# A change to a kernel

A Trainium2 kernel in raw Bass. Each change is traced through the code before it is run; then its result is given, and at the end why.

## The inputs

The reference program's inputs, by name, type and shape:

~~~text
x: float32 [2, 512, 128]
ctx_1024: float32 [2, 32, 128]
mask_BxS2_bf1: bool [2, 32]
g_xattn: float32 [1]
g_ffn: float32 [1]
L0_xattn_ln_x_g: float32 [128]
L0_xattn_ln_x_b: float32 [128]
L0_xattn_ln_l_g: float32 [128]
L0_xattn_ln_l_b: float32 [128]
L0_xattn_qn_g: float32 [64]
L0_xattn_kn_g: float32 [64]
L0_xattn_Wq: float32 [128, 1024]
L0_xattn_Wkv: float32 [128, 2048]
L0_xattn_Wout: float32 [1024, 128]
L0_xattn_bout: float32 [128]
L0_ffn_kernel_router_DE: float32 [128, 8]
L0_ffn_kernel_gating_EDF: float32 [8, 128, 256]
L0_ffn_kernel_up_EDF: float32 [8, 128, 256]
L0_ffn_kernel_down_EFD: float32 [8, 256, 128]
~~~

## The kernel

This version passes the check below. Parts that the changes do not touch are left out, as marked.

~~~python
from contextlib import ExitStack
import concourse.bass as bass
from concourse import mybir
P = 128
F32 = mybir.dt.float32
F32R = mybir.dt.float32r
F16 = mybir.dt.float16
BF16 = mybir.dt.bfloat16
U8 = mybir.dt.uint8
ALU = mybir.AluOpType
ACT = mybir.ActivationFunctionType
AX_X = mybir.AxisListType.X
LN_EPS = 1e-5
RMS_EPS = 1e-8
V_SCALE = 32.0
MASKED = 1e30
def flamingo_gated_block(nc, x, ctx_in, mask, g_xattn, g_ffn, ln_x_g, ln_x_b, ln_l_g, ln_l_b, qn_g, kn_g,
                         Wq, Wkv, Wout, bout, router, w_gate, w_up, w_down, out):
    B, N, D = x.shape
    C = ctx_in.shape[1]
    DH = qn_g.shape[0]
    INNER = Wq.shape[1]
    H = INNER // DH
    HG = 4
    NG = H // HG
    GC = HG * DH
    QT = N // P
    T = B * QT
    KEYS = N + C
    UNIT = QT * HG
    UNITS = B * NG
    ITEMS = UNITS * UNIT
    PER = B * UNIT
    KSTEPS = HG + 1
    TILES = QT + 1
    E, _, F = w_gate.shape
    FC = F // P
    W3 = 3 * GC
    with ExitStack() as ctx:
        def sb(name, shape, dt):
            return ctx.enter_context(nc.sbuf_tensor(name, shape, dt))
        def ps(name, shape, dt):
            return ctx.enter_context(nc.psum_tensor(name, shape, dt))
        def sem(name):
            return ctx.enter_context(nc.semaphore(name))
        scores = [ps(f"scores{k}", [P, 1024], F32) for k in range(2)]
        turned = ps("turned", [P, 512], F32)
        attn_o = ps("attn_o", [P, 512], F32)
        proj_qk = ps("proj_qk", [P, 512], F32)
        proj_v = ps("proj_v", [P, 512], F32)
        x_sb = sb("x_sb", [P, T, D], F32)
        ctx_sb = sb("ctx_sb", [B * C, D], F32)
        gains = sb("gains", [P, 4], F32)
        head_gains = sb("head_gains", [P, 2, DH], F32)
# ... lines 55 to 58 left out
        mask_u8 = sb("mask_u8", [1, B * C], U8)
# ... lines 60 to 83 left out
        LNW = B * N + (B - 1) * C + P
        lnT_hi = sb("lnT_hi", [P, LNW], F32R)
        lnT_lo = sb("lnT_lo", [P, LNW], F32R)
        squares = [sb(f"squares{k}", [P, 512], F32) for k in range(2)]
# ... lines 88 to 101 left out
        NM, SUMS, RAW, SPLIT = 4, 4, 4, 4
# ... lines 103 to 128 left out
        x_in, ctx_inn, gains_in = sem("x_in"), sem("ctx_inn"), sem("gains_in")
# ... lines 130 to 133 left out
        head_gain_ok = sem("head_gain_ok")
        whi_ok, wlo_ok = sem("whi_ok"), sem("wlo_ok")
        bn_ok, var_ok, lnl_ok, lne_ok, newton = sem("bn_ok"), sem("var_ok"), sem("lnl_ok"), sem("lne_ok"), sem("newton")
        z_ok, zT_ok, lnT_ok, lnhi_ok, lnlo_ok = sem("z_ok"), sem("zT_ok"), sem("lnT_ok"), sem("lnhi_ok"), sem("lnlo_ok")
        qk_mm, sq_ok, ss_ok, ms_ok, rl_ok, re_ok = (sem(n) for n in
                                                   ("qk_mm", "sq_ok", "ss_ok", "ms_ok", "rl_ok", "re_ok"))
        rms_step, norm_ok, gain_ok, qkhi_ok, qklo_ok = (sem(n) for n in
                                                        ("rms_step", "norm_ok", "gain_ok", "qkhi_ok", "qklo_ok"))
        qkT_ok, qkst_ok, v_mm, vhi_ok, vlo_ok = (sem(n) for n in ("qkT_ok", "qkst_ok", "v_mm", "vhi_ok", "vlo_ok"))
# ... lines 143 to 156 left out
        def need(eng, s, i, per, c):
            if isinstance(i, int):
                if per * i + c > 0:
                    eng.wait_ge(s, per * i + c)
            else:
                eng.wait_ge(s, i * per + max(c, 1))
        FIRST = 9
        QK_SLOT = [-7, -4, -1, 2, 5]
        V_SLOT = [2, 5, 8, 11, 14]
        T_SLOT = [s + 7 for s in QK_SLOT]
        def is_item(i, n):
            return not isinstance(i, int) or 0 <= PER * i + n < ITEMS
        def units_at(i, n):
            for u, s in ((n // UNIT + 1, n % UNIT), (n // UNIT + 2, n % UNIT - UNIT)):
                if s >= QK_SLOT[0] and (not isinstance(i, int) or 0 <= B * i + u < UNITS):
                    yield u, s
        def tiles_at(i, n, slots, lag):
            for u, s in units_at(i, n):
                for t, at in enumerate(slots):
                    if at + lag == s:
                        yield u, t, TILES * u + t
        def run_slots(eng, slot):
            for n in range(QK_SLOT[0] - UNIT, FIRST):
                slot(0, n)
            with eng.Fori(0, NG - 1) as i:
                for n in range(FIRST, FIRST + PER):
                    slot(i, n)
            for n in range(FIRST, PER + 8):
                slot(NG - 1, n)
        def rows_cols(t):
            return (C, GC) if t == 0 else (P, 0)
        def steps_of(i, n):
            k = KSTEPS * (n // HG) + n % HG
            if n % HG == 0 and is_item(i, n - 1):
                yield k - 1, True
            if is_item(i, n):
                yield k, False
        KP = KSTEPS * PER // HG
        TP = TILES * B
        GP = PER // HG
        CH_B0A, CH_CTX, CH_B0B, CH_B1A, CH_B1B, CH_2A, CH_2B = range(7)
        CHAIN_ROWS = [P, B * C, P, P, P, P, P]
        CHAIN_COLS = [QT, 1, QT, QT, QT, QT, QT]
        XPER = 2 * B * FC
        XFIRST = 6
        XSLOTS = E * B * FC
        def is_slot(i, n):
            return not isinstance(i, int) or 0 <= XPER * i + n < XSLOTS
        def run_expert_slots(eng, slot):
            for n in range(-2, XFIRST):
                slot(0, n)
            with eng.Fori(0, E // 2 - 1) as i:
                for n in range(XFIRST, XFIRST + XPER):
                    slot(i, n)
            for n in range(XFIRST, XPER + 4):
                slot(E // 2 - 1, n)
        def expert_of(n):
            return n // 4, (n % 4) // FC, n % FC
        block = ctx.enter_context(nc.Block())
        @block.sync
        def _(sp):
            x_v = x.rearrange("b (t p) d -> p (b t) d", p=P)
            sp.dma_start(x_sb[:, 0:QT, :], x_v[:, 0:QT, :]).then_inc(x_in, 16)
            wq_v = Wq.rearrange("d (g c) -> d g c", g=NG)
            wkv_v = Wkv.rearrange("d (k g c) -> d k g c", k=2, g=NG)
            w_v = wqkv[:, :].rearrange("p (g k c) -> p g k c", g=NG, k=3)
            sp.dma_start(w_v[:, 0, 0, :], wq_v[:, 0, :]).then_inc(w0_in, 16)
            sp.dma_start(w_v[:, 0, 1:3, :], wkv_v[:, :, 0, :]).then_inc(w0_in, 16)
            sp.dma_start(x_sb[:, QT:T, :], x_v[:, QT:T, :]).then_inc(x_in2, 16)
            sp.dma_start(w_v[:, 1:NG, 0, :], wq_v[:, 1:NG, :]).then_inc(w_in, 16)
            sp.dma_start(w_v[:, 1:NG, 1, :], wkv_v[:, 0, 1:NG, :]).then_inc(w_in, 16)
            sp.dma_start(w_v[:, 1:NG, 2, :], wkv_v[:, 1, 1:NG, :]).then_inc(w_in, 16)
            sp.dma_start(bout_b[:, :], bout.partition_broadcast(P)).then_inc(rest_in, 16)
            sp.dma_start(wr[:, :], router).then_inc(rest_in, 16)
            sp.dma_start(wout[:, :, :], Wout.rearrange("(c p) d -> p c d", p=P)).then_inc(rest_in, 16)
            sp.dma_start(wg[:, :].rearrange("p (e f) -> p e f", e=E), w_gate.rearrange("e d f -> d e f")).then_inc(moe_in, 16)
            sp.dma_start(wu[:, :].rearrange("p (e f) -> p e f", e=E), w_up.rearrange("e d f -> d e f")).then_inc(moe_in, 16)
            sp.dma_start(wd[:, :].rearrange("p (e c d) -> p e c d", e=E, c=FC),
                         w_down.rearrange("e (c p) d -> p e c d", p=P)).then_inc(moe_in, 16)
            def slot(i, n):
                for u, t, tau in tiles_at(i, n, V_SLOT, 1):
                    if t == 0:
                        if isinstance(i, int):
                            need(sp, vlo_ok, i, TP, tau + 1)
                        else:
                            need(sp, o_ok, i, GP, QT * (u - 1))
                        for h in range(HG):
                            sp.dma_start(
                                v_bd[u % B][C * h:C * (h + 1), :, DH * h:DH * (h + 1)],
                                v_ctx[u % B][:, h, :, :]).then_inc(vbd_ok, 16)
                for u, t, tau in tiles_at(i, n, T_SLOT, 1):
                    if t == TILES - 1:
                        need(sp, qkst_ok, i, TP, tau + 1)
                        sp.dma_start(k_sw[u % B][0:DH, :, :], k_st[u % B][DH:P, :, :]).then_inc(ksw_ok, 16)
                        sp.dma_start(k_sw[u % B][DH:P, :, :], k_st[u % B][0:DH, :, :]).then_inc(ksw_ok, 16)
            sp.wait_ge(const_ok, 1)
            run_slots(sp, slot)
            out_v = out.rearrange("b (t p) d -> p (b t) d", p=P)
            for half in range(B):
                sp.wait_ge(y_ok, (E - 1) * B * QT + (half + 1) * QT)
                sp.dma_start(out_v[:, half * QT:(half + 1) * QT, :], x1[:, half * QT:(half + 1) * QT, :]).then_inc(out_ok, 16)
            sp.wait_ge(out_ok, 16 * B)
        @block.gpsimd
        def _(pool):
            nc.gpsimd.memset(ident[:, :], 0.0).then_inc(const_z, 1)
            nc.gpsimd.memset(ones_row[:, :], 1.0)
            for e in range(E):
                nc.gpsimd.memset(falling[:, e:e + 1], float(E - e))
            pool.wait_ge(const_z, 1)
            nc.gpsimd.affine_select(out=ident[:, :], in_=ident[:, :], compare_op=ALU.not_equal, fill=1.0, base=0,
                                    pattern=[[-1, P]], channel_multiplier=1).then_inc(ident_h_ok, 1)
            for part in (lnT_hi, lnT_lo):
                nc.gpsimd.memset(part[:, B * (N + C):LNW].bitcast(F32), 0.0)
            for k in range(2):
                nc.gpsimd.memset(qk_hl[k][:, :, :, :], 0.0)
            for k in range(B):
                last = nc.gpsimd.memset(v_bd[k][:, :, :], 0.0)
            last.then_inc(const_ok, 1)
            for g in range(NG):
                pool.wait_ge(whi_ok, g + 1)
                cols = slice(g * W3, (g + 1) * W3)
                nc.gpsimd.tensor_tensor(wqkv_lo[:, cols], wqkv[:, cols], wqkv_hi[:, cols].bitcast(F32),
                                        ALU.subtract).then_inc(wlo_ok, 1)
                if g == 0:
                    pool.wait_ge(head_gain_ok, 1)
            def slot(i, n):
                for u, t, tau in tiles_at(i, n, QK_SLOT, 3):
                    if t:
                        need(pool, norm_ok, i, TP, tau + 1)
                        q = qk[tau % 2][:, 0:GC].rearrange("p (h d) -> p h d", d=DH)
                        nc.gpsimd.tensor_tensor(q, q, head_gain[:, :].unsqueeze(1).broadcast_to([P, HG, DH]),
                                                ALU.mult).then_inc(gain_ok, 1)
                for u, t, tau in tiles_at(i, n, QK_SLOT, 5):
                    rows, c0 = rows_cols(t)
                    need(pool, qkhi_ok, i, TP, tau + 1)
                    hl = qk_hl[tau % 2]
                    nc.gpsimd.tensor_tensor(
                        hl[0:rows, c0 // DH:8, 1, :], qk[tau % 2][0:rows, c0:512].rearrange("p (h d) -> p h d", d=DH),
                        hl[0:rows, c0 // DH:8, 0, :], ALU.subtract).then_inc(qklo_ok, 1)
                for k, is_ctx in steps_of(i, n - 3):
                    w = P if is_ctx else 512
                    need(pool, phi_ok, i, KP, k + 1)
                    need(pool, pv_ok, i, KP, k + 1 - SPLIT)
                    nc.gpsimd.tensor_tensor(p_lo[k % SPLIT][:, 0:w], p_raw[k % RAW][:, 0:w], p_hi[k % SPLIT][:, 0:w],
                                            ALU.subtract).then_inc(plo_ok, 1)
            run_slots(pool, slot)
            def expert_slot(i, n):
                e, half, c = expert_of(n + 2)
                if (n + 2) % 4 == 0 and is_slot(i, n + 2):
                    need(pool, wsp_hi, i, 4, 2 * e + 2)
                    need(pool, u_mm, i, XPER, 4 * (e - 1))
                    for k, w in enumerate((wg, wu)):
                        nc.gpsimd.tensor_tensor(wgu_lo[e % 2][:, k * F:(k + 1) * F], w[:, bass.ds(i * (2 * F) + e * F, F)],
                                                wgu_hi[e % 2][:, k * F:(k + 1) * F].bitcast(F32),
                                                ALU.subtract).then_inc(wsp_lo, 1)
            run_expert_slots(pool, expert_slot)
        @block.scalar
        def _(act):
            act.dma_start(gates[:, 0:1], g_xattn.partition_broadcast(P)).then_inc(gates_in, 16)
            act.dma_start(gates[:, 1:2], g_ffn.partition_broadcast(P)).then_inc(gates_in, 16)
            act.dma_start(ctx_sb[:, :], ctx_in.rearrange("b c d -> (b c) d")).then_inc(ctx_inn, 16)
            for k, g in enumerate((ln_l_g, ln_l_b, ln_x_g, ln_x_b)):
                act.dma_start(gains[:, k:k + 1], g.unsqueeze(1)).then_inc(gains_in, 16)
            act.dma_start(head_gains[:, 0, :], qn_g.partition_broadcast(P)).then_inc(gains_in, 16)
            act.dma_start(head_gains[:, 1, :], kn_g.partition_broadcast(P)).then_inc(gains_in, 16)
            act.dma_start(mask_u8[:, :], mask.rearrange("b c -> (b c)").unsqueeze(0)).then_inc(gains_in, 16)
            act.wait_ge(gates_in, 32)
            nc.scalar.activation(gates_t[:, :], gates[:, :], ACT.Tanh).then_inc(gate_ok, 1)
            nc.scalar.preload_act_table_set("natural_log_exp_and_others")
            def rsqrt_start(c):
                r, n = CHAIN_ROWS[c], CHAIN_COLS[c]
                act.wait_ge(var_ok, c + 1)
                nc.scalar.activation(ln_l[0:r, c, 0:n], ln_v[0:r, c, 0:n], ACT.Ln).then_inc(lnl_ok, 1)
                act.wait_ge(lnl_ok, c + 1)
                nc.scalar.activation(ln_e[0:r, c, 0:n], ln_l[0:r, c, 0:n], ACT.Exp, scale=-0.5).then_inc(lne_ok, 1)
            def weights_hi(g):
                act.wait_ge(w0_in if g == 0 else w_in, 32 if g == 0 else 48)
                nc.scalar.copy(wqkv_hi[:, g * W3:(g + 1) * W3], wqkv[:, g * W3:(g + 1) * W3]).then_inc(whi_ok, 1)
            rsqrt_start(CH_B0A)
            rsqrt_start(CH_CTX)
            weights_hi(0)
            rsqrt_start(CH_B0B)
            rsqrt_start(CH_B1A)
            act.wait_ge(gains_in, 16 * 7)
            def with_gain(k, bank, cols, g):
                act.wait_ge(zT_ok, k + 1)
                w = cols.stop - cols.start
                nc.scalar.activation(lnT[:, cols], bank[:, 0:w], ACT.Identity, scale=gains[:, g:g + 1],
                                     bias=gains[:, g + 1:g + 2]).then_inc(lnT_ok, 1)
            with_gain(0, turned, slice(B * N, B * N + B * C), 2)
            with_gain(1, proj_qk, slice(0, N), 0)
            rsqrt_start(CH_B1B)
            weights_hi(1)
            with_gain(2, proj_v, slice(N, B * N), 0)
            weights_hi(2)
            weights_hi(3)
            def raw(i, k, w):
                need(act, pT_ok, i, KP, k + 1)
                need(act, plo_ok, i, KP, k + 1 - RAW)
                nc.scalar.copy(p_raw[k % RAW][:, 0:w], turned[:, 0:w]).then_inc(raw_ok, 1)
            def slot(i, n):
                rms = list(tiles_at(i, n, QK_SLOT, 2))
                m = n - 1
                if is_item(i, m):
                    g = m // HG
                    need(act, max_ok, i, PER, m + 1)
                    need(act, pT_ok, i, KP, KSTEPS * (g - 1))
                    need(act, o_ok, i, GP, g - SUMS + 1)
                    nc.scalar.activation(probs[g % 2][:, m % HG, :], scores[m % 2][:, 0:KEYS], ACT.Exp,
                                         bias=neg_max[:, m % NM:m % NM + 1],
                                         accum_out=sums[:, g % SUMS, m % HG:m % HG + 1]).then_inc(exp_ok, 1)
                for u, t, tau in rms:
                    rows, c0 = rows_cols(t)
                    need(act, ms_ok, i, TP, tau + 1)
                    nc.scalar.activation(rms_l[0:rows, tau % 2, c0 // DH:8], meansq[0:rows, tau % 2, c0 // DH:8],
                                         ACT.Ln).then_inc(rl_ok, 1)
                for u, t, tau in rms:
                    rows, c0 = rows_cols(t)
                    need(act, rl_ok, i, TP, tau + 1)
                    nc.scalar.activation(rms_e[0:rows, tau % 2, c0 // DH:8], rms_l[0:rows, tau % 2, c0 // DH:8],
                                         ACT.Exp, scale=-0.5).then_inc(re_ok, 1)
                steps = list(steps_of(i, n - 2))
                if steps and steps[0][1]:
                    raw(i, steps[0][0], P)
                for u, t, tau in tiles_at(i, n, V_SLOT, 0):
                    rows, _ = rows_cols(t)
                    need(act, v_mm, i, TP, tau + 1)
                    if t == 0:
                        need(act, vbd_ok, i, 16 * HG * B, 16 * HG * (u - 1))
                        o = v_ctx[u % B][:, :, 0, :]
                        p = proj_v[0:C, 0:GC].rearrange("p (h d) -> p h d", d=DH)
                    else:
                        need(act, pv_ok, i, KP, KSTEPS * QT * (u - 1) - 1)
                        o = v_hl[u % B][:, 0, t - 1, :]
                        p = proj_v[:, 0:GC]
                    nc.scalar.activation(o, p, ACT.Copy, scale=V_SCALE).then_inc(vhi_ok, 1)
                for u, t, tau in tiles_at(i, n, QK_SLOT, 1):
                    rows, c0 = rows_cols(t)
                    need(act, qk_mm, i, TP, tau + 1)
                    need(act, ss_ok, i, TP, tau - 1)
                    nc.scalar.activation(squares[tau % 2][0:rows, c0:512], proj_qk[0:rows, c0:512],
                                         ACT.Square).then_inc(sq_ok, 1)
                for u, t, tau in tiles_at(i, n, T_SLOT, 1):
                    need(act, qkT_ok, i, TP, tau + 1)
                    need(act, s_ok, i, PER, UNIT * (u - 1))
                    tr = proj_v[:, :].bitcast(F16)
                    if t == 0:
                        nc.scalar.copy(k_st[u % B][:, :, N:KEYS],
                                       tr[:, 512:1024].rearrange("p (h c) -> p h c", c=P)[:, :, 0:C]).then_inc(qkst_ok, 1)
                    else:
                        cols = slice((t - 1) * P, t * P)
                        nc.scalar.copy(q_st[u % B][:, :, cols], tr[:, 0:512].rearrange("p (h c) -> p h c", c=P))
                        nc.scalar.copy(k_st[u % B][:, :, cols],
                                       tr[:, 512:1024].rearrange("p (h c) -> p h c", c=P)).then_inc(qkst_ok, 1)
                if steps and not steps[-1][1]:
                    raw(i, steps[-1][0], 512)
            run_slots(act, slot)
            for t in range(T):
                act.wait_ge(oT_mm, t + 1)
                if t >= 2:
                    act.wait_ge(y_mm, t - 1)
                nc.scalar.copy(oT[t % 2][:, 0:512], scores[t % 2][:, 0:512]).then_inc(oTa_ok, 1)
            rsqrt_start(CH_2A)
            rsqrt_start(CH_2B)
            for b in range(B):
                act.wait_ge(z2T_ok, b + 1)
                nc.scalar.copy(x2T[:, b * N:(b + 1) * N], (turned, attn_o)[b][:, :]).then_inc(x2T_ok, 1)
                act.wait_ge(x2T_ok, b + 1)
                nc.scalar.copy(x2T_hi[:, b * N:(b + 1) * N], x2T[:, b * N:(b + 1) * N]).then_inc(x2hi_ok, 1)
# ... lines 426 to 430 left out
            def expert_slot(i, n):
                e, half, c = expert_of(n + 2)
                if (n + 2) % 4 == 0 and is_slot(i, n + 2):
                    need(act, u_mm, i, XPER, 4 * (e - 1))
                    for k, w in enumerate((wg, wu)):
                        nc.scalar.copy(wgu_hi[e % 2][:, k * F:(k + 1) * F],
                                       w[:, bass.ds(i * (2 * F) + e * F, F)]).then_inc(wsp_hi, 1)
                if is_slot(i, n):
                    need(act, g_mm, i, XPER, n + 1)
                    need(act, gt_ok, i, XPER, n - 1)
                    nc.scalar.activation(th[n % 2][:, :], scores[n % 2][:, 0:512], ACT.Tanh, scale=0.5).then_inc(th_ok, 1)
            run_expert_slots(act, expert_slot)
        @block.vector
        def _(dve):
            def norm_stats(k, rows, src):
                nc.vector.bn_stats(stats[0:rows, k, :], src).then_inc(bn_ok, 1)
            def norm_moments(k, rows, done):
                dve.wait_ge(bn_ok, done)
                return nc.vector.bn_aggr(moments[0:rows, k, :], stats[0:rows, k, :])
            step = [0]
            def link(ins):
                step[0] += 1
                ins.then_inc(newton, 1)
                dve.wait_ge(newton, step[0])
            def rsqrt_finish(c):
                r, n = CHAIN_ROWS[c], CHAIN_COLS[c]
                v, e = ln_v[0:r, c, 0:n], ln_e[0:r, c, 0:n]
                a = [ln_t[0:r, c, k, 0:n] for k in range(3)]
                dve.wait_ge(lne_ok, c + 1)
                link(nc.vector.tensor_tensor(a[0], e, e, ALU.mult))
                link(nc.vector.tensor_tensor(a[1], a[0], v, ALU.mult))
                link(nc.vector.tensor_scalar(a[2], a[1], -0.5, 1.5, ALU.mult, ALU.add))
                link(nc.vector.tensor_tensor(ln_r[0:r, c, 0:n], a[2], e, ALU.mult))
            def first_norm(b, c):
                tiles = range(b * QT, (b + 1) * QT)
                dve.wait_ge(x_in if b == 0 else x_in2, 16)
                done = bn[0]
                for t in tiles:
                    norm_stats(t, P, x_sb[:, t, :])
                    bn[0] += 1
                for k, t in enumerate(tiles):
                    last = norm_moments(t, P, done + k + 1)
                link(last)
                nc.vector.tensor_scalar(ln_v[:, c, :], moments[:, b * QT:(b + 1) * QT, 1], LN_EPS, None,
                                        ALU.add).then_inc(var_ok, 1)
            def second_norm(b, c1, c2):
                var = moments[:, b * QT:(b + 1) * QT, 1]
                link(nc.vector.tensor_tensor(ln_t[:, c2, 0, :], ln_r[:, c1, :], ln_r[:, c1, :], ALU.mult))
                link(nc.vector.tensor_tensor(ln_t[:, c2, 1, :], ln_t[:, c2, 0, :], var, ALU.mult))
                nc.vector.tensor_scalar(ln_v[:, c2, :], ln_t[:, c2, 1, :], LN_EPS, None, ALU.add).then_inc(var_ok, 1)
            def normalise(b, c1, c2):
                link(nc.vector.tensor_tensor(ln_s[:, b * QT:(b + 1) * QT], ln_r[:, c1, :], ln_r[:, c2, :], ALU.mult))
                for t in range(b * QT, (b + 1) * QT):
                    nc.vector.tensor_scalar(z[:, t, :], x_sb[:, t, :], moments[:, t, 0:1], ln_s[:, t:t + 1],
                                            ALU.subtract, ALU.mult).then_inc(z_ok, 1)
            def split_ln(k, cols):
                dve.wait_ge(lnT_ok, k + 1)
                nc.vector.tensor_copy(lnT_hi[:, cols], lnT[:, cols]).then_inc(lnhi_ok, 1)
                dve.wait_ge(lnhi_ok, k + 1)
                nc.vector.tensor_tensor(lnT_lo[:, cols], lnT[:, cols], lnT_hi[:, cols].bitcast(F32),
                                        ALU.subtract).then_inc(lnlo_ok, 1)
# ... lines 492 to 510 left out
            nc.vector.tensor_copy(ident_h[:, :], ident[:, :]).then_inc(ident_h_ok, 1)
            dve.wait_ge(gains_in, 16 * 7)
            nc.vector.scalar_tensor_tensor(out=head_gain[:, :], in0=head_gains[:, 0, :], scalar=DH ** -0.5,
                                           in1=head_gains[:, 1, :], op0=ALU.mult, op1=ALU.mult).then_inc(head_gain_ok, 1)
            nc.vector.tensor_scalar(mask_row[:, :], mask_u8[:, :], 1.0, MASKED, ALU.subtract, ALU.mult).then_inc(mask_ok, 1)
            dve.wait_ge(const_ok, 1)
            split_ln(0, slice(B * N, B * N + B * C))
            split_ln(1, slice(0, N))
            rsqrt_finish(CH_B1B)
            normalise(1, CH_B1A, CH_B1B)
            split_ln(2, slice(N, B * N))
            def newton_step(i, n, k):
                for u, t, tau in tiles_at(i, n, QK_SLOT, 2):
                    rows, c0 = rows_cols(t)
                    h0 = c0 // DH
                    e = rms_e[0:rows, tau % 2, h0:8]
                    a = [rms_t[0:rows, tau % 2, j, h0:8] for j in range(2)]
                    if k == 0:
                        need(dve, re_ok, i, TP, tau + 1)
                        nc.vector.tensor_tensor(a[0], e, meansq[0:rows, tau % 2, h0:8], ALU.mult).then_inc(rms_step, 1)
                    elif k == 1:
                        need(dve, rms_step, i, 3 * TP, 3 * tau + 1)
                        nc.vector.scalar_tensor_tensor(out=a[1], in0=a[0], scalar=-0.5, in1=e, op0=ALU.mult,
                                                       op1=ALU.mult).then_inc(rms_step, 1)
                    else:
                        need(dve, rms_step, i, 3 * TP, 3 * tau + 2)
                        nc.vector.scalar_tensor_tensor(out=rms_r[0:rows, tau % 2, h0:8], in0=a[1], scalar=1.5, in1=e,
                                                       op0=ALU.add, op1=ALU.mult).then_inc(rms_step, 1)
            def slot(i, n):
                if n % HG == 1 and is_item(i, n - 9):
                    g = (n - 9) // HG
                    need(dve, pv_ok, i, KP, KSTEPS * (g + 1))
                    need(dve, den_ok, i, 2 * GP, 2 * g + 2)
                    if g % QT == QT - 1 and (not isinstance(i, int) or B * i + g // QT + 2 < UNITS):
                        need(dve, vlo_ok, i, TP, TILES * (g // QT + 2) + 1)
                    u, qt = g // QT, g % QT
                    t = (u % B) * QT + qt
                    o = o_sb[:, bass.ds(i * GC + (t * INNER + (u // B) * GC), GC)].rearrange("p (h d) -> p h d", d=DH)
                    nc.vector.tensor_tensor(o, attn_o[:, 0:GC].rearrange("p (h d) -> p h d", d=DH),
                                            inv_sums[:, g % 2, :].unsqueeze(2).broadcast_to([P, HG, DH]),
                                            ALU.mult).then_inc(o_ok, 1)
                if is_item(i, n):
# ... lines 553 to 574 left out
                for u, t, tau in tiles_at(i, n, V_SLOT, 0):
# ... lines 576 to 579 left out
                    else:
                        hi, lo = v_hl[u % B][:, 0, t - 1, :], v_hl[u % B][:, 1, t - 1, :]
                        p = proj_v[:, 0:GC]
                    nc.vector.scalar_tensor_tensor(out=lo, in0=p, scalar=V_SCALE, in1=hi, op0=ALU.mult,
                                                   op1=ALU.subtract).then_inc(vlo_ok, 1)
                newton_step(i, n, 2)
                if n % HG == 2 and is_item(i, n - 3):
                    g = (n - 3) // HG
                    need(dve, den_ok, i, 2 * GP, 2 * g + 1)
                    need(dve, o_ok, i, GP, g - 1)
                    nc.vector.reciprocal(inv_sums[:, g % 2, :], sums_s[:, g % 2, :]).then_inc(den_ok, 1)
                for u, t, tau in tiles_at(i, n, QK_SLOT, 2):
                    rows, c0 = rows_cols(t)
                    need(dve, rms_step, i, 3 * TP, 3 * tau + 3)
                    need(dve, qklo_ok, i, TP, tau - 1)
                    nc.vector.tensor_tensor(qk[tau % 2][0:rows, c0:512].rearrange("p (h d) -> p h d", d=DH),
                                            proj_qk[0:rows, c0:512].rearrange("p (h d) -> p h d", d=DH),
                                            rms_r[0:rows, tau % 2, c0 // DH:8].unsqueeze(2).broadcast_to(
                                                [rows, 8 - c0 // DH, DH]), ALU.mult).then_inc(norm_ok, 1)
                for u, t, tau in tiles_at(i, n, QK_SLOT, 3):
                    rows, c0 = rows_cols(t)
                    if t:
                        need(dve, gain_ok, i, B * QT, QT * u + t)
                    else:
                        need(dve, norm_ok, i, TP, tau + 1)
                    need(dve, qkT_ok, i, TP, tau - 1)
                    nc.vector.tensor_copy(qk_hl[tau % 2][0:rows, c0 // DH:8, 0, :],
                                          qk[tau % 2][0:rows, c0:512].rearrange("p (h d) -> p h d", d=DH)).then_inc(qkhi_ok, 1)
                for u, t, tau in tiles_at(i, n, QK_SLOT, 1):
                    rows, c0 = rows_cols(t)
                    h0 = c0 // DH
                    need(dve, sq_ok, i, TP, tau + 1)
                    need(dve, norm_ok, i, TP, tau - 1)
# ... lines 613 to 619 left out
            def oT_half(t):
                dve.wait_ge(oT_mm, t + 1)
                if t >= 2:
                    dve.wait_ge(y_mm, t - 1)
                nc.vector.tensor_copy(oT[t % 2][:, 512:1024], scores[t % 2][:, 512:1024]).then_inc(oTv_ok, 1)
            dve.wait_ge(rest_in, 16 * 3)
            nc.vector.tensor_copy(wr_hl[:, 0, :], wr[:, :]).then_inc(wr_ok, 1)
# ... lines 627 to 657 left out
            def over(v):
                return v.unsqueeze(2).broadcast_to([P, T, E])
            fall = falling[:, :].unsqueeze(1).broadcast_to([P, T, E])
            rstep = [0]
            def rlink(ins):
                rstep[0] += 1
                ins.then_inc(rt_step, 1)
                dve.wait_ge(rt_step, rstep[0])
# ... lines 666 to 702 left out
            def expert_slot(i, n):
# ... lines 704 to 715 left out
                if is_slot(i, m) and m % FC == FC - 1:
                    e, half, _ = expert_of(m)
                    need(dve, d_mm, i, XPER, m + 1)
                    for k in range(QT):
                        t = half * QT + k
                        need(dve, y_ok, i, 2 * T, T * (e - 1) + t + 1)
                        nc.vector.scalar_tensor_tensor(
                            out=x1[:, t, :], in0=(turned, attn_o)[half][:, k * D:(k + 1) * D],
                            scalar=w_tok[:, t, bass.ds(i * 2 + e, 1)], in1=x1[:, t, :], op0=ALU.mult,
                            op1=ALU.add).then_inc(y_ok, 1)
            run_expert_slots(dve, expert_slot)
        @block.tensor
        def _(pe):
            pe.wait_ge(ident_h_ok, 1)
            pe.wait_ge(z_ok, 1)
            nc.tensor.transpose(turned[:, 0:B * C], z[0:B * C, T, :], ident[0:B * C, 0:B * C]).then_inc(zT_ok, 1)
            for b, bank in enumerate((proj_qk, proj_v)):
                for t in range(QT):
                    pe.wait_ge(z_ok, 1 + b * QT + t + 1)
                    last = nc.tensor.transpose(bank[:, t * P:(t + 1) * P], z[:, b * QT + t, :], ident[:, :])
                last.then_inc(zT_ok, 1)
            pe.wait_ge(ident_h_ok, 2)
            pe.wait_ge(mask_ok, 1)
            def project(i, u, t, out_ap, c0, cols):
                first = B * N + (u % B) * C if t == 0 else (u % B) * N + (t - 1) * P
                toks = slice(first, first + P)
                w = bass.ds(i * W3 + ((u // B) * W3 + c0), cols)
                nc.tensor.matmul(out_ap, lnT_hi[:, toks], wqkv_hi[:, w], start=True, stop=False)
                nc.tensor.matmul(out_ap, lnT_hi[:, toks], wqkv_lo[:, w], start=False, stop=False)
                return nc.tensor.matmul(out_ap, lnT_lo[:, toks], wqkv_hi[:, w], start=False, stop=True)
            def proj_v_free(i, u, s):
                jobs = sorted([(a, 0, t) for t, a in enumerate(V_SLOT)] + [(a, 1, t) for t, a in enumerate(T_SLOT)])
                k = jobs.index(s)
                v, (_, kind, t) = (u, jobs[k - 1]) if k else (u - 1, jobs[-1])
                need(pe, (vlo_ok, qkst_ok)[kind], i, TP, TILES * v + t + 1)
            def times_values(i, k, cols, o, vh, vl, wait, start, stop):
                hi, lo = p_hi[k % SPLIT], p_lo[k % SPLIT]
                if wait:
                    need(pe, phi_ok, i, KP, k + 1)
                nc.tensor.matmul(o, hi[:, cols], vh, start=start, stop=False, skip_group_check=True)
                nc.tensor.matmul(o, hi[:, cols], vl, start=False, stop=False, skip_group_check=True)
                if wait:
                    need(pe, plo_ok, i, KP, k + 1)
                return nc.tensor.matmul(o, lo[:, cols], vh, start=False, stop=stop, skip_group_check=True)
            def slot(i, n):
                if (n - 5) % HG == 0 and is_item(i, n - 6):
                    u = (n - 6) // UNIT
                    if (n - 6) % UNIT == HG - 1:
                        need(pe, vbd_ok, i, 16 * HG * B, 16 * HG * (u + 1))
                    times_values(i, KSTEPS * ((n - 5) // HG) - 1, slice(0, P), attn_o[:, 0:GC], v_bd[u % B][:, 0, :],
                                 v_bd[u % B][:, 1, :], True, False, True).then_inc(pv_ok, 1)
                if is_item(i, n):
                    u, qt, h = n // UNIT, (n % UNIT) // HG, n % HG
                    b = u % B
                    if n % UNIT == 0:
                        need(pe, qkst_ok, i, TP, TILES * (u + 1))
                        need(pe, ksw_ok, i, 32 * B, 32 * (u + 1))
                    need(pe, exp_ok, i, PER, n - 1)
                    q = q_st[b][:, h, qt * P:(qt + 1) * P]
                    s = scores[n % 2]
                    nc.tensor.matmul(s[:, 0:N], q, k_st[b][:, h, 0:N], start=True, stop=False)
                    nc.tensor.matmul(s[:, N:KEYS], q, k_st[b][:, h, N:KEYS], start=True, stop=False)
                    nc.tensor.matmul(s[:, 0:N], q, k_sw[b][:, h, 0:N], start=False, stop=True)
                    nc.tensor.matmul(s[:, N:KEYS], q, k_sw[b][:, h, N:KEYS], start=False, stop=False)
                    nc.tensor.matmul(s[:, N:KEYS], ones_row[:, :], mask_row[:, b * C:(b + 1) * C], start=False,
                                     stop=True).then_inc(s_ok, 1)
                for u, t, tau in tiles_at(i, n, V_SLOT, 0):
                    proj_v_free(i, u, (V_SLOT[t], 0, t))
                    project(i, u, t, proj_v[:, 0:GC], 2 * GC, GC).then_inc(v_mm, 1)
                if (n - 2) % HG == 0 and is_item(i, n - 3):
                    g = (n - 3) // HG
                    need(pe, pack_ok, i, GP, g + 1)
                    need(pe, raw_ok, i, KP, KSTEPS * g + HG)
                    nc.tensor.transpose(turned[:, 0:P], probs_c[g % 2][:, :], ident[:, :]).then_inc(pT_ok, 1)
                if is_item(i, n - 2):
                    m = n - 2
# ... lines 792 to 794 left out
                    for c in range(QT):
                        last = nc.tensor.transpose(turned[:, c * P:(c + 1) * P],
                                                   probs[(m // HG) % 2][:, m % HG, c * P:(c + 1) * P], ident[:, :])
                    last.then_inc(pT_ok, 1)
                for u, t, tau in tiles_at(i, n, QK_SLOT, 0):
                    need(pe, wlo_ok, i, 1, u // B + 1)
                    if isinstance(i, int) and i == 0 and u < B:
                        pe.wait_ge(lnlo_ok, (2 if u == 0 else 3) if t else 1)
                    need(pe, norm_ok, i, TP, tau)
                    _, c0 = rows_cols(t)
                    project(i, u, t, proj_qk[:, c0:512], c0, 2 * GC - c0).then_inc(qk_mm, 1)
                for u, t, tau in tiles_at(i, n, T_SLOT, 0):
                    proj_v_free(i, u, (T_SLOT[t], 1, t))
                    need(pe, qklo_ok, i, TP, tau + 1)
                    _, c0 = rows_cols(t)
                    tr = proj_v[:, :].bitcast(F16)
                    for j in range(c0 // DH, 8):
                        last = nc.tensor.transpose(tr[:, j * P:(j + 1) * P], qk_hl[tau % 2][:, j, :, :], ident_h[:, :])
                    last.then_inc(qkT_ok, 1)
                if is_item(i, n - 5):
                    m = n - 5
                    u, h = m // UNIT, m % HG
                    if m % UNIT == 0:
                        need(pe, vlo_ok, i, TP, TILES * (u + 1))
                    if h == 0:
                        need(pe, o_ok, i, GP, m // HG)
                    k = KSTEPS * (m // HG) + h
                    for c in range(QT):
                        vh, vl = (v_hl[u % B][:, part, c, h * DH:(h + 1) * DH] for part in range(2))
                        last = times_values(i, k, slice(c * P, (c + 1) * P), attn_o[:, h * DH:(h + 1) * DH], vh, vl,
                                            c == 0, h == 0 and c == 0, False)
                    last.then_inc(pv_ok, 1)
            run_slots(pe, slot)
            def turn(t):
                if t < 2:
                    pe.wait_ge(o_ok, NG * T)
                else:
                    pe.wait_ge(oTa_ok, t - 1)
                    pe.wait_ge(oTv_ok, t - 1)
                for c in range(H // 2):
                    last = nc.tensor.transpose(scores[t % 2][:, c * P:(c + 1) * P],
                                               o_sb[:, t * INNER + c * P:t * INNER + (c + 1) * P], ident[:, :])
                last.then_inc(oT_mm, 1)
# ... lines 838 to 897 left out
_INS = ['x', 'ctx_1024', 'mask_BxS2_bf1', 'g_xattn', 'g_ffn', 'L0_xattn_ln_x_g', 'L0_xattn_ln_x_b', 'L0_xattn_ln_l_g',
# ... lines 899 to 901 left out
_OUTS = [((2, 512, 128), 'float32')]
def kernel(**inputs):
# ... lines 904 to 909 left out
    for name in _INS:
        a = _np.ascontiguousarray(inputs[name])
        arrays[f"in_{name}_dram"] = a
        args.append(nc.dram_tensor(f"in_{name}_dram", a.shape, _mybir.dt.from_np(a.dtype), kind="ExternalInput").ap())
    for k, (shape, dtype) in enumerate(_OUTS):
        dt = _mybir.dt.from_np(_np.dtype(dtype))
        args.append(nc.dram_tensor(f"out_{k}_dram", shape, dt, kind="ExternalOutput").ap())
# ... lines 917 to 921 left out
~~~

## The check

Each version is built for the chip and then run in the instruction-level simulator with its race detector on. The run must end, and the outputs must be finite and agree with the reference within bounds. A version can fail by a data race, a semaphore race, a deadlock, NaN or inf, wrong values, a read of memory that it has not written, or a refusal by the build. The simulator fills memory that was never written with NaN and refuses most reads of bytes that still belong to an earlier tile.

## Change 1, to the kernel above

~~~diff
--- before.py
+++ after.py
@@ -164,6 +164,18 @@
         QK_SLOT = [-7, -4, -1, 2, 5]
         V_SLOT = [2, 5, 8, 11, 14]
         T_SLOT = [s + 7 for s in QK_SLOT]
+        FIRST_QK = [s - UNIT + 4 for s in range(TILES)]
+        first_shift = {id(QK_SLOT): FIRST_QK, id(T_SLOT): [s + 7 for s in FIRST_QK],
+                       id(V_SLOT): [s + 7 for s in FIRST_QK]}
+        WEIGHTS = [-6, -5, -4]
+        BATCH1 = -7
+        def is_first(i, u):
+            return isinstance(i, int) and B * i + u == 0
+        def qk_bank(i, u, t):
+            return (scores[1][:, 512:1024], scores[0][:, 0:512], scores[0][:, 512:1024], scores[1][:, 0:512],
+                    proj_qk[:, :])[t] if is_first(i, u) else proj_qk[:, :]
+        def turn_bank(i, u, t):
+            return ((attn_o, turned)[t % 2] if is_first(i, u) else proj_v)[:, :].bitcast(F16)
         def is_item(i, n):
             return not isinstance(i, int) or 0 <= PER * i + n < ITEMS
         def units_at(i, n):
@@ -173,10 +185,12 @@
         def tiles_at(i, n, slots, lag):
             for u, s in units_at(i, n):
                 for t, at in enumerate(slots):
+                    if is_first(i, u):
+                        at = first_shift[id(slots)][t] + UNIT
                     if at + lag == s:
                         yield u, t, TILES * u + t
         def run_slots(eng, slot):
-            for n in range(QK_SLOT[0] - UNIT, FIRST):
+            for n in range(FIRST_QK[0], FIRST):
                 slot(0, n)
             with eng.Fori(0, NG - 1) as i:
                 for n in range(FIRST, FIRST + PER):
@@ -220,9 +234,14 @@
             wq_v = Wq.rearrange("d (g c) -> d g c", g=NG)
             wkv_v = Wkv.rearrange("d (k g c) -> d k g c", k=2, g=NG)
             w_v = wqkv[:, :].rearrange("p (g k c) -> p g k c", g=NG, k=3)
+            for k, g in enumerate((ln_l_g, ln_l_b, ln_x_g, ln_x_b)):
+                sp.dma_start(gains[:, k:k + 1], g.unsqueeze(1)).then_inc(gains_in, 16)
             sp.dma_start(w_v[:, 0, 0, :], wq_v[:, 0, :]).then_inc(w0_in, 16)
             sp.dma_start(w_v[:, 0, 1:3, :], wkv_v[:, :, 0, :]).then_inc(w0_in, 16)
             sp.dma_start(x_sb[:, QT:T, :], x_v[:, QT:T, :]).then_inc(x_in2, 16)
+            sp.dma_start(head_gains[:, 0, :], qn_g.partition_broadcast(P)).then_inc(gains_in, 16)
+            sp.dma_start(head_gains[:, 1, :], kn_g.partition_broadcast(P)).then_inc(gains_in, 16)
+            sp.dma_start(mask_u8[:, :], mask.rearrange("b c -> (b c)").unsqueeze(0)).then_inc(gains_in, 16)
             sp.dma_start(w_v[:, 1:NG, 0, :], wq_v[:, 1:NG, :]).then_inc(w_in, 16)
             sp.dma_start(w_v[:, 1:NG, 1, :], wkv_v[:, 0, 1:NG, :]).then_inc(w_in, 16)
             sp.dma_start(w_v[:, 1:NG, 2, :], wkv_v[:, 1, 1:NG, :]).then_inc(w_in, 16)
@@ -272,14 +291,16 @@
             for k in range(B):
                 last = nc.gpsimd.memset(v_bd[k][:, :, :], 0.0)
             last.then_inc(const_ok, 1)
-            for g in range(NG):
+            def weights_lo(g):
                 pool.wait_ge(whi_ok, g + 1)
                 cols = slice(g * W3, (g + 1) * W3)
                 nc.gpsimd.tensor_tensor(wqkv_lo[:, cols], wqkv[:, cols], wqkv_hi[:, cols].bitcast(F32),
                                         ALU.subtract).then_inc(wlo_ok, 1)
-                if g == 0:
-                    pool.wait_ge(head_gain_ok, 1)
+            weights_lo(0)
+            pool.wait_ge(head_gain_ok, 1)
             def slot(i, n):
+                if isinstance(i, int) and i == 0 and n - 5 in WEIGHTS:
+                    weights_lo(1 + WEIGHTS.index(n - 5))
                 for u, t, tau in tiles_at(i, n, QK_SLOT, 3):
                     if t:
                         need(pool, norm_ok, i, TP, tau + 1)
@@ -315,11 +336,7 @@
             act.dma_start(gates[:, 0:1], g_xattn.partition_broadcast(P)).then_inc(gates_in, 16)
             act.dma_start(gates[:, 1:2], g_ffn.partition_broadcast(P)).then_inc(gates_in, 16)
             act.dma_start(ctx_sb[:, :], ctx_in.rearrange("b c d -> (b c) d")).then_inc(ctx_inn, 16)
-            for k, g in enumerate((ln_l_g, ln_l_b, ln_x_g, ln_x_b)):
-                act.dma_start(gains[:, k:k + 1], g.unsqueeze(1)).then_inc(gains_in, 16)
-            act.dma_start(head_gains[:, 0, :], qn_g.partition_broadcast(P)).then_inc(gains_in, 16)
-            act.dma_start(head_gains[:, 1, :], kn_g.partition_broadcast(P)).then_inc(gains_in, 16)
-            act.dma_start(mask_u8[:, :], mask.rearrange("b c -> (b c)").unsqueeze(0)).then_inc(gains_in, 16)
+            nc.scalar.preload_act_table_set("exp_and_others")
             act.wait_ge(gates_in, 32)
             nc.scalar.activation(gates_t[:, :], gates[:, :], ACT.Tanh).then_inc(gate_ok, 1)
             nc.scalar.preload_act_table_set("natural_log_exp_and_others")
@@ -346,15 +363,16 @@
             with_gain(0, turned, slice(B * N, B * N + B * C), 2)
             with_gain(1, proj_qk, slice(0, N), 0)
             rsqrt_start(CH_B1B)
-            weights_hi(1)
-            with_gain(2, proj_v, slice(N, B * N), 0)
-            weights_hi(2)
-            weights_hi(3)
             def raw(i, k, w):
                 need(act, pT_ok, i, KP, k + 1)
                 need(act, plo_ok, i, KP, k + 1 - RAW)
                 nc.scalar.copy(p_raw[k % RAW][:, 0:w], turned[:, 0:w]).then_inc(raw_ok, 1)
             def slot(i, n):
+                if isinstance(i, int) and i == 0:
+                    if n == BATCH1:
+                        with_gain(2, turned, slice(N, B * N), 0)
+                    if n in WEIGHTS:
+                        weights_hi(1 + WEIGHTS.index(n))
                 rms = list(tiles_at(i, n, QK_SLOT, 2))
                 m = n - 1
                 if is_item(i, m):
@@ -394,12 +412,12 @@
                     rows, c0 = rows_cols(t)
                     need(act, qk_mm, i, TP, tau + 1)
                     need(act, ss_ok, i, TP, tau - 1)
-                    nc.scalar.activation(squares[tau % 2][0:rows, c0:512], proj_qk[0:rows, c0:512],
+                    nc.scalar.activation(squares[tau % 2][0:rows, c0:512], qk_bank(i, u, t)[0:rows, c0:512],
                                          ACT.Square).then_inc(sq_ok, 1)
                 for u, t, tau in tiles_at(i, n, T_SLOT, 1):
                     need(act, qkT_ok, i, TP, tau + 1)
                     need(act, s_ok, i, PER, UNIT * (u - 1))
-                    tr = proj_v[:, :].bitcast(F16)
+                    tr = turn_bank(i, u, t)
                     if t == 0:
                         nc.scalar.copy(k_st[u % B][:, :, N:KEYS],
                                        tr[:, 512:1024].rearrange("p (h c) -> p h c", c=P)[:, :, 0:C]).then_inc(qkst_ok, 1)
@@ -518,7 +536,6 @@
             split_ln(1, slice(0, N))
             rsqrt_finish(CH_B1B)
             normalise(1, CH_B1A, CH_B1B)
-            split_ln(2, slice(N, B * N))
             def newton_step(i, n, k):
                 for u, t, tau in tiles_at(i, n, QK_SLOT, 2):
                     rows, c0 = rows_cols(t)
@@ -537,6 +554,8 @@
                         nc.vector.scalar_tensor_tensor(out=rms_r[0:rows, tau % 2, h0:8], in0=a[1], scalar=1.5, in1=e,
                                                        op0=ALU.add, op1=ALU.mult).then_inc(rms_step, 1)
             def slot(i, n):
+                if isinstance(i, int) and n == BATCH1:
+                    split_ln(2, slice(N, B * N))
                 if n % HG == 1 and is_item(i, n - 9):
                     g = (n - 9) // HG
                     need(dve, pv_ok, i, KP, KSTEPS * (g + 1))
@@ -593,7 +612,7 @@
                     need(dve, rms_step, i, 3 * TP, 3 * tau + 3)
                     need(dve, qklo_ok, i, TP, tau - 1)
                     nc.vector.tensor_tensor(qk[tau % 2][0:rows, c0:512].rearrange("p (h d) -> p h d", d=DH),
-                                            proj_qk[0:rows, c0:512].rearrange("p (h d) -> p h d", d=DH),
+                                            qk_bank(i, u, t)[0:rows, c0:512].rearrange("p (h d) -> p h d", d=DH),
                                             rms_r[0:rows, tau % 2, c0 // DH:8].unsqueeze(2).broadcast_to(
                                                 [rows, 8 - c0 // DH, DH]), ALU.mult).then_inc(norm_ok, 1)
                 for u, t, tau in tiles_at(i, n, QK_SLOT, 3):
@@ -729,11 +748,12 @@
             pe.wait_ge(ident_h_ok, 1)
             pe.wait_ge(z_ok, 1)
             nc.tensor.transpose(turned[:, 0:B * C], z[0:B * C, T, :], ident[0:B * C, 0:B * C]).then_inc(zT_ok, 1)
-            for b, bank in enumerate((proj_qk, proj_v)):
+            def turn_rows(b, bank):
                 for t in range(QT):
                     pe.wait_ge(z_ok, 1 + b * QT + t + 1)
                     last = nc.tensor.transpose(bank[:, t * P:(t + 1) * P], z[:, b * QT + t, :], ident[:, :])
                 last.then_inc(zT_ok, 1)
+            turn_rows(0, proj_qk)
             pe.wait_ge(ident_h_ok, 2)
             pe.wait_ge(mask_ok, 1)
             def project(i, u, t, out_ap, c0, cols):
@@ -758,6 +778,9 @@
                     need(pe, plo_ok, i, KP, k + 1)
                 return nc.tensor.matmul(o, lo[:, cols], vh, start=False, stop=stop, skip_group_check=True)
             def slot(i, n):
+                if isinstance(i, int) and n == BATCH1:
+                    pe.wait_ge(lnT_ok, 1)
+                    turn_rows(1, turned)
                 if (n - 5) % HG == 0 and is_item(i, n - 6):
                     u = (n - 6) // UNIT
                     if (n - 6) % UNIT == HG - 1:
@@ -780,7 +803,10 @@
                     nc.tensor.matmul(s[:, N:KEYS], ones_row[:, :], mask_row[:, b * C:(b + 1) * C], start=False,
                                      stop=True).then_inc(s_ok, 1)
                 for u, t, tau in tiles_at(i, n, V_SLOT, 0):
-                    proj_v_free(i, u, (V_SLOT[t], 0, t))
+                    if not is_first(i, u):
+                        proj_v_free(i, u, (V_SLOT[t], 0, t))
+                    elif t:
+                        need(pe, vlo_ok, i, TP, tau)
                     project(i, u, t, proj_v[:, 0:GC], 2 * GC, GC).then_inc(v_mm, 1)
                 if (n - 2) % HG == 0 and is_item(i, n - 3):
                     g = (n - 3) // HG
@@ -800,14 +826,22 @@
                     need(pe, wlo_ok, i, 1, u // B + 1)
                     if isinstance(i, int) and i == 0 and u < B:
                         pe.wait_ge(lnlo_ok, (2 if u == 0 else 3) if t else 1)
-                    need(pe, norm_ok, i, TP, tau)
+                        if u == 0 and t == TILES - 1:
+                            pe.wait_ge(lnT_ok, 2)
+                    if not is_first(i, u):
+                        need(pe, norm_ok, i, TP, tau)
                     _, c0 = rows_cols(t)
-                    project(i, u, t, proj_qk[:, c0:512], c0, 2 * GC - c0).then_inc(qk_mm, 1)
+                    project(i, u, t, qk_bank(i, u, t)[:, c0:512], c0, 2 * GC - c0).then_inc(qk_mm, 1)
                 for u, t, tau in tiles_at(i, n, T_SLOT, 0):
-                    proj_v_free(i, u, (T_SLOT[t], 1, t))
+                    if not is_first(i, u):
+                        proj_v_free(i, u, (T_SLOT[t], 1, t))
+                    elif t == 1:
+                        pe.wait_ge(lnT_ok, 3)
+                    elif t > 1:
+                        need(pe, qkst_ok, i, TP, tau - 1)
                     need(pe, qklo_ok, i, TP, tau + 1)
                     _, c0 = rows_cols(t)
-                    tr = proj_v[:, :].bitcast(F16)
+                    tr = turn_bank(i, u, t)
                     for j in range(c0 // DH, 8):
                         last = nc.tensor.transpose(tr[:, j * P:(j + 1) * P], qk_hl[tau % 2][:, j, :, :], ident_h[:, :])
                     last.then_inc(qkT_ok, 1)
~~~

### Trace

1. The hunks, in order.
   - Schedule helpers: `FIRST_QK`, `first_shift`, `WEIGHTS`, `BATCH1`, `is_first`, `qk_bank` (four `scores` halves plus `proj_qk`), `turn_bank` (`attn_o`/`turned`).
   - `tiles_at` re-times unit 0; `run_slots` starts at `FIRST_QK[0]`.
   - sync: seven small loads move here from act, still on `gains_in`.
   - pool: `weights_lo(g)`; g 1 to 3 go into slots, on `whi_ok`/`wlo_ok`.
   - act: loads removed, a preload of `exp_and_others` added, `weights_hi(1..3)` and `with_gain(2, turned, ...)` go into slots; Square reads `qk_bank`; the copies into `q_st`/`k_st` read `turn_bank`.
   - vector: `split_ln(2)` goes into slot -7; the normalise reads `qk_bank`.
   - tensor: `turn_rows(1, turned)` at slot -7; the V, QK and T waits change for unit 0.

2. Numbers. The output (2, 512, 128) gives B=2, N=512, QT=4, TILES=5. HG=4 gives UNIT=16, and four weight groups give NG=4, so PER=32, TP=10 and UNITS=8. `FIRST_QK = [s - UNIT + 4 ...]` is [-12, -11, -10, -9, -8]. The T and V lists are those plus 7: [-5, -4, -3, -2, -1].

3. Moved loads. `gains_in` still receives 7 increments of 16, and both readers wait for 16 * 7 = 112, the full total, so partial completions cannot satisfy them. `w0_in` and `x_in2` keep their counts. This place holds.

4. Slot -7. PE runs `pe.wait_ge(lnT_ok, 1)` and then `turn_rows(1, turned)`. Could it overwrite the context transpose still being read? `with_gain(0, turned, ...)` raises `lnT_ok` to 1 on completion, so the read is over. Act waits `zT_ok` 3, which the last transpose raises. Vector waits `lnT_ok` 3. The `z_ok` 9 that PE needs comes from `normalise(1, ...)`, before vector's slots. PE's slots -12 to -8 need `lnlo_ok` 1 and 2, `wlo_ok` 1 and `lnT_ok` 2, all raised before slot -7. No cycle here.

5. Early projections without `norm_ok`. Tiles 0 to 4 go to scores[1] upper, scores[0] lower, scores[0] upper, scores[1] lower and `proj_qk`. Each half is 512 fp32, one 2 KiB bank, so each is a bank of its own. `proj_qk` was read by `with_gain(1)`, and `if u == 0 and t == TILES - 1: pe.wait_ge(lnT_ok, 2)` covers that. Unit 1 tile 0 at slot -7 needs `norm_ok` 5, raised by vector in slot -6 for tile 4; vector's way there needs only PE slots up to -7's `turn_rows`, which precede that wait. Clean.

6. Double buffers at one tile per slot. Square waits `ss_ok` tau-1, vector's sums wait `norm_ok` tau-1, the normalise waits `qklo_ok` tau-1, and the high half waits `qkT_ok` tau-1. Tile 2's high half at slot -7 needs `qkT_ok` 1, from PE's slot -5. PE reaches slot -5 only past slot -7, where its last wait is `norm_ok` 5. Is that circular? `norm_ok` 5 is in vector's slot -6, behind tile 2's high half in slot -7 (-10 + 3 = -7).

7. Following that: tile 2 has tau=2, and `need(dve, qkT_ok, i, TP, tau - 1)` is a wait for 1. `qkT_ok` 1 is raised by T tile 0, at PE slot -5. PE slot -7 holds unit 1 QK tile 0, tau=5: `if not is_first(i, u): need(pe, norm_ok, i, TP, tau)` waits for 5. `norm_ok` counts normalises. On vector, tile 4's normalise is lag 2 at -8 + 2 = -6, after slot -7. So PE waits in slot -7 for vector's slot -6, and vector waits in slot -7 for PE's slot -5. That is a cycle. Does any other instruction raise `qkT_ok` or `norm_ok` earlier? The printed increments are only these: T transposes for `qkT_ok`, the normalise for `norm_ok`. Tile 3's normalise in slot -7 also precedes the high half, leaving `norm_ok` at 4.

8. Does unit 1 tile 0 really sit at n=-7? For n=-7, n // 16 = -1, so the pair (0, 9) and the pair (1, -7) are yielded; s = -7 passes `s >= QK_SLOT[0]`. `is_first(0, 1)` is false, so at = -7 and lag 0 matches. Yes. Tile 2 lag 3: at = -10 + 16 = 6, plus 3 is 9 = s for unit 0. Yes.

9. End of unit 0, as a second place. T tile 4 has at = -1 + 16 = 15. Lag 0 lands at n=-1 (s=15). Lag 1 needs s=16. At n=0, `n // UNIT + 1` is 1, so only units 1 and 2 are offered, and unit 0 is never yielded. Act's copy of tile 4 into `q_st`/`k_st` is therefore never issued, nor is sync's `k_sw` transfer for unit 0. PE's slot 0 waits `need(pe, qkst_ok, i, TP, TILES * (u + 1))` = 5, while unit 0 gives 4. The next increment is unit 1's tile 0, whose transposes PE issues at slot 0 after this wait. `ksw_ok` 32 also lacks unit 0's two transfers. A second hang, independent of the first.

10. Remaining places. `turn_bank`: tile 0 `attn_o`, tile 1 `turned` behind `lnT_ok` 3, later tiles behind `qkst_ok` tau-1, so each bank is evacuated first. V for unit 0 waits `vlo_ok` tau, and the first use of `proj_v` now has no earlier owner. `weights_hi` at -6 to -4 feeds `weights_lo` at -1 to 1, with `wlo_ok` waited for by unit 2. Item 0's scores matmuls would reuse banks read by Square and the normalise, but the `qkst_ok` wait stands in front.

11. The slot lines partly left out (vector 553 to 574, 576 to 579 and 613 to 619, tensor 792 to 794) are not needed: both stalls rest on printed waits and printed increments.

12. Weighing: no unordered access shows in the slots before the stall. PE at slot -7 on `norm_ok` 5 and vector at slot -7 on `qkT_ok` 1 wait on each other on every schedule; the lost tile 4 evacuation would stop the run at slot 0 in any case. The forecast is a deadlock.

Verdict before the run: it deadlocks (chance of passing: 3 in 100).

### Result

The version deadlocked.

~~~text
DeadlockException: Deadlock detected!
simulate(): machine quiescent with 47 timeline(s) still parked — deadlock:
  core 0 I-154: parked on SemWait { wait: SyncWait { sync_type: semaphore, id: 133, ant_name: Some("norm_ok"), wait_mode: sem_ge_imm, wait_value: Some(3), wait_reg: None }, receive_overhead_ns: 35 }
  core 0 I-1932: parked on SemWait { wait: SyncWait { sync_type: semaphore, id: 136, ant_name: Some("qklo_ok"), wait_mode: sem_ge_imm, wait_value: Some(1), wait_reg: None }, receive_overhead_ns: 7 }
[cut]
~~~

## Trying a fix

The message, cut after two waits, shows `norm_ok` at 3 and `qklo_ok` at 1. With `FIRST_QK` one slot apart, pool slot -7 holds tile 2's gain, waiting `norm_ok` 3, before tile 0's low half, the first `qklo_ok`. Vector's tile 2 normalise in slot -8 waits `qklo_ok` 1 and would raise `norm_ok` to 3: a cycle earlier than steps 6 and 7's. Pool must subtract first. Those steps' cycle and step 9's lost copy come from the T offset of 7. T tile 0 must precede unit 1's projection at -7, and tile 4's lag 1 must stay below slot 0. Offset 4 gives T slots -8 to -4 and serves both. Wider spacing would instead lengthen the compressed prologue.

~~~diff
--- before.py
+++ after.py
@@ -166,5 +166,5 @@
         T_SLOT = [s + 7 for s in QK_SLOT]
         FIRST_QK = [s - UNIT + 4 for s in range(TILES)]
-        first_shift = {id(QK_SLOT): FIRST_QK, id(T_SLOT): [s + 7 for s in FIRST_QK],
+        first_shift = {id(QK_SLOT): FIRST_QK, id(T_SLOT): [s + 4 for s in FIRST_QK],
                        id(V_SLOT): [s + 7 for s in FIRST_QK]}
         WEIGHTS = [-6, -5, -4]
@@ -302,10 +302,4 @@
                 if isinstance(i, int) and i == 0 and n - 5 in WEIGHTS:
                     weights_lo(1 + WEIGHTS.index(n - 5))
-                for u, t, tau in tiles_at(i, n, QK_SLOT, 3):
-                    if t:
-                        need(pool, norm_ok, i, TP, tau + 1)
-                        q = qk[tau % 2][:, 0:GC].rearrange("p (h d) -> p h d", d=DH)
-                        nc.gpsimd.tensor_tensor(q, q, head_gain[:, :].unsqueeze(1).broadcast_to([P, HG, DH]),
-                                                ALU.mult).then_inc(gain_ok, 1)
                 for u, t, tau in tiles_at(i, n, QK_SLOT, 5):
                     rows, c0 = rows_cols(t)
@@ -315,4 +309,10 @@
                         hl[0:rows, c0 // DH:8, 1, :], qk[tau % 2][0:rows, c0:512].rearrange("p (h d) -> p h d", d=DH),
                         hl[0:rows, c0 // DH:8, 0, :], ALU.subtract).then_inc(qklo_ok, 1)
+                for u, t, tau in tiles_at(i, n, QK_SLOT, 3):
+                    if t:
+                        need(pool, norm_ok, i, TP, tau + 1)
+                        q = qk[tau % 2][:, 0:GC].rearrange("p (h d) -> p h d", d=DH)
+                        nc.gpsimd.tensor_tensor(q, q, head_gain[:, :].unsqueeze(1).broadcast_to([P, HG, DH]),
+                                                ALU.mult).then_inc(gain_ok, 1)
                 for k, is_ctx in steps_of(i, n - 3):
                     w = P if is_ctx else 512
~~~

Pool raises `qklo_ok` 1 before asking for `norm_ok` 3. PE raises `qkT_ok` 1 in slot -8, before waiting for `norm_ok` 5. Tile 4's copy and the `k_sw` transfers fall in slot -3, so `qkst_ok` 5 and `ksw_ok` 32 are reachable. T tile 1 stays behind `turn_rows(1, turned)` in slot -7. The risks are a further wait in the left-out vector lines, or a race among the borrowed banks; the printed waits show neither, so a pass is likelier. Chance of passing: 83 in 100.

The patched version passed the check.

The run confirms that the patched version completes in the simulator; it was not run on a chip. The swap and the T offset were not tested apart. The patch cures the fault, adds no wait and keeps the one-slot spacing. It gives up only three slots of room before unit 0's turns. The 3 and the 1 in the message are the counts waited for, not those reached.

## Why change 1 failed

The rule is that an engine's later instruction cannot pass its own wait, which agrees with the strict FIFO queues that the Trainium skill's PSUM page gives VectorE and GpSimd. In the passing kernel the tiles were three slots apart: unit 0's tile 0 had its low half at -18, tile 2 its gain at -14.

`units_at` adds a second rule: unit 0 is last offered at slot -1, so every lagged stage of it has to fall there or earlier.

A chip would hang too: the Trainium skill's debugging page names unsatisfiable semaphore waits as a hang cause (not run).

The trace in hindsight. The deadlock was forecast by another cycle than the reported one. Step 6 named "the normalise waits `qklo_ok` tau-1" but never ran it against the pool's slot -7.

False: step 5, "needs only PE slots up to -7's `turn_rows`": vector also needs `qkT_ok` 1 from PE's slot -5, as step 7 found. False: steps 7 and 12, vector waiting in slot -7 on `qkT_ok` 1: it stops in slot -8, with `norm_ok` at 2.

Step 7's cycle and step 9's lost tile 4 are real in the code but lie behind the reported stall (not run alone). The patched version has neither: its turns run at -8 to -4, their last copy at -3. The forecast did not rest on left-out lines.

To carry over. When a software pipeline's tiles are moved closer together, recompute for each engine the slot of every lagged stage and check that a stage freeing a buffer stands before any wait on the same engine that needs that buffer's next use.
